# A change to a kernel

A Trainium2 kernel in raw Bass. Each change is traced through the code before it is run; then its result is given, and at the end why.

## The inputs

The reference program's inputs, by name, type and shape:

~~~text
x: float32 [64, 128, 256]
ctx_1024: float32 [64, 128, 256]
L0_xattn_W_q: float32 [256, 256]
L0_xattn_b_q: float32 [256]
L0_xattn_W_k: float32 [256, 256]
L0_xattn_b_k: float32 [256]
L0_xattn_W_v: float32 [256, 256]
L0_xattn_b_v: float32 [256]
L0_xattn_W_out: float32 [256, 256]
L0_xattn_b_out: float32 [256]
L0_ffn_W1: float32 [8, 256, 1024]
L0_ffn_b1: float32 [8, 1024]
L0_ffn_W2: float32 [8, 512, 256]
L0_ffn_b2: float32 [8, 256]
L0_ffn_Wr: float32 [256, 8]
L0_ffn_br: float32 [8]
~~~

## The kernel

This version passes the check below. Parts that the changes do not touch are left out, as marked.

~~~python
import math
from contextlib import ExitStack
import concourse.bass as bass
from concourse import mybir
F32 = mybir.dt.float32
F32R = mybir.dt.float32r
BF16 = mybir.dt.bfloat16
I32 = mybir.dt.int32
U32 = mybir.dt.uint32
ALU = mybir.AluOpType
ACT = mybir.ActivationFunctionType
AX_X = mybir.AxisListType.X
P = 128
D = 256
KC = D // P
H = 16
DH = D // H
E = 8
TOPK = 2
F = 512
FC = F // P
EPS = 1e-5
SCALE = DH ** -0.5
GB = 4
LB = 8
HC = 4
NCH = H // HC
ROW = 272
TOK, GATE = D, D + 1
EB = 2 * P
ET = EB // P
C_ID, C_TRI, C_ONE, C_I8, C_BASE, C_THR, C_BLK, C_T8, C_P, C_PAR, C_END = 0, 128, 256, 384, 392, 400, 464, 608, 672, 673, 675
C_BQ, C_BK, C_BV, C_WR, C_ALL = 675, 677, 679, 681, 700
DT = 32
LG, RK, CN = D, D + 32, D + 96
# ... lines 36 to 56 stand in the diff
        return t * per + (per if done is None else done)
    def groups(t, per=1):
        return (t // GB + 1) * per
    def pairs(t, per=1):
        return (t // 2 + 1) * per
# ... lines 62 to 80 stand in the diff
        def sb(name, shape, dt):
            return ctx.enter_context(nc.sbuf_tensor(name, shape, dt))
        def overlaid(name, first, second):
            pair, need = [], 0
            for tiles in (first, second):
                with ExitStack() as part:
                    pair.append([part.enter_context(nc.sbuf_tensor(*tile)) for tile in tiles])
                need = max(need, sum(math.prod(shape[1:]) for _, shape, _ in tiles))
            sb(name, [P, need], F32)
            return pair
        bank = [ctx.enter_context(nc.psum_tensor(f"bank{i}", [P, 512], F32)) for i in range(8)]
        (w_in, x_in, c_in, xn, t_hi, t_lo, w_hi3, w_lo3), (w2l, w2h, xh, xl, yg) = overlaid(
            "inputs_then_w2",
            [("w_in", [P, 4, KC, D], F32), ("x_in", [P, LB, D], F32), ("ctx_T", [P, 2, KC, GB * P], F32), ("xn", [P, LB, D], F32),
             ("t_hi", [P, 2, 4, GB * P], F32R), ("t_lo", [P, 2, 4, GB * P], F32R),
             ("w_hi", [P, 3, KC, D], F32R), ("w_lo", [P, 3, KC, D], F32R)],
            [("w2_lo", [P, E * FC * D], F32R), ("w2_hi", [P, E * FC * D], F32R),
             ("block_T_hi", [P, 2, KC, EB], F32R), ("block_T_lo", [P, 2, KC, EB], F32R), ("y_gated", [P, 2, ET, D], F32)])
        (qT0, qT1, kT, va, pT, nmr), (w1r1, w1h1, w1l1, ah, al, sa, ac, b2g) = overlaid(
            "heads_then_blocks",
            [("q_T0", [P, 3, GB * P], F32), ("q_T1", [P, 2, GB * P], F32), ("k_T_by_parity", [P, 2, KC, 2, GB * P], F32),
             ("v_ones", [P, LB, H, 32], F32), ("probs_T", [P, NCH, 512], F32), ("minus_max_rows", [P, 2, HC * P], BF16)],
# ... lines 103 to 114 stand in the diff
        s_carry = sem("carry_added")
        bke = sb("bk_by_parity", [P, KC, 2], F32)
# ... lines 117 to 128 left out
        nm1 = sb("ln1_minus_mean", [P, 2], F32)
        nb1 = sb("ln1_shift", [P, 2, 2], F32)
# ... lines 131 to 144 stand in the diff
        ve2 = sb("ln2_var_eps", [P, 1], F32)
# ... lines 146 to 153 stand in the diff
        ixf = sb("top_idx_f", [P, GB, TOPK], F32)
        oh = sb("onehot", [P, GB, TOPK, E], F32)
# ... lines 156 to 184 left out
        s_top = sem("top_vals_done"); s_ix = sem("top_idx_done"); s_ixf = sem("top_idx_f_done"); s_oh = sem("onehot_done")
        s_mask = sem("mask_done"); s_gd = sem("gate_diff_done"); s_ge = sem("gate_exp_done")
        s_gden = sem("gate_den_done"); s_g1 = sem("gate1_done"); s_g2 = sem("gate2_done"); s_gg = sem("gates_oh_done")
        s_rk = sem("rank_done"); s_tp = sem("rank_read"); s_dsel = sem("dest_sel_done"); s_dstf = sem("dest_f_done")
        s_route = sem("routing_done"); s_zero = sem("v_zeroed"); s_zro = sem("zeros_set"); s_ones = sem("ones_set"); s_sc = sem("rows_scattered"); s_free = sem("row_buffers_free")
        b1r = sb("b1_rows", [E * 2 * FC, P], F32)
# ... lines 191 to 208 stand in the diff
        w1h0 = sb("w1_hi0", [P, KC, 2 * F], F32R)
        w1l0 = sb("w1_lo0", [P, KC, 2 * F], F32R)
        w1r, w1h, w1l = (w1r0, w1r1), (w1h0, w1h1), (w1l0, w1l1)
# ... lines 212 to 217 stand in the diff
        s_w2 = [sem(f"w2_expert{e}_loaded") for e in range(E)]; s_w2h = sem("w2_hi_done"); s_w2l = sem("w2_lo_done"); s_w2lp = sem("w2_lo_by_pool")
        s_pad = sem("idle_rows_ready"); s_pd = sem("idle_rows_stored")
        s_ld = [sem(f"block_loaded{k}") for k in range(2)]
        s_w1 = [[sem(f"block_w1_part{c}_loaded{k}") for c in range(KC)] for k in range(2)]; s_w1h = sem("block_w1_hi"); s_w1l = sem("block_w1_lo")
        s_meta = sem("block_meta_read"); s_bT = sem("block_T_done"); s_bh = sem("block_hi_done"); s_bl = sem("block_lo_done")
# ... lines 223 to 228 stand in the diff
            def load_x(t):
                if real(t - LB):
                    sp.wait_ge(s_xn, count(t - LB))
                sp.dma_start(x_in[:, t % LB, :], x[t]).then_inc(s_ldx[t % LB], 16)
# ... lines 233 to 249 left out
            def slot(t):
                if real(t - 3):
                    sp.wait_ge(s_x2, count(t - 3))
                    sp.dma_start(out[(t - 3) * P:(t - 2) * P, :], x2[:, (t - 3) % 2, :]).then_inc(s_x2d[(t - 3) % 2], 16)
                if real(t - 1):
                    if real(t - 3):
                        sp.wait_ge(s_xb, count(t - 3))
                    sp.dma_start(xres[:, (t - 1) % 2, :], x[t - 1]).then_inc(s_ldr[(t - 1) % 2], 16)
                if real(t + 14):
                    load_x(t + 14)
                if t % GB == 0 and real(t + 3 * GB):
                    load_c(t // GB + 3)
                if real(t):
                    sp.wait_ge(s_mT, count(t))
                    for part in range(2):
# ... lines 265 to 271 stand in the diff
                sp.dma_start(xb[:, u % 2], xs[bass.ds(r, EB), :].rearrange("(t p) c -> p t c", p=P)).then_inc(s_ld[u % 2], 16)
            def load_w1(i, u):
                e = sp.value_load(tab[0:1, 0, bass.ds(blk(i, u), 1)], min_val=0, max_val=E - 1)
                for c in range(KC):
                    if has(i, u - 2):
                        sp.wait_ge(s_w1h, upto(i, u - 2, KC, c + 1))
# ... lines 278 to 299 stand in the diff
                    sp.wait_ge(s_free, EARLY)
                    load_rows(0, 0)
                    load_rows(0, 1)
                if t == NB:
                    sp.wait_ge(s_pv, count(NB - 1, NCH))
                    load_w1(0, 1)
            before()
            for t in range(NB + 1):
                slot(t)
                prepare(t)
# ... lines 310 to 316 stand in the diff
            def split3(dst, a_hi, a_lo, b_hi, b_lo):
                n = len(a_hi)
                for c in range(n):
                    mm(dst, a_hi[c], b_hi[c], start=(c == 0), stop=False)
                    mm(dst, a_hi[c], b_lo[c], start=False, stop=False)
                    last = mm(dst, a_lo[c], b_hi[c], start=False, stop=(c == n - 1))
                return last
            def to_T(t, bk):
                pe.wait_ge(s_xn, count(t))
                for c in range(KC):
                    last = nc.tensor.transpose(bk[:, c * P:(c + 1) * P], xn[:, t % LB, c * P:(c + 1) * P], ident)
# ... lines 328 to 452 left out
            def slot(t):
# ... lines 454 to 494 left out
                if real(t - 1):
                    pv(t - 1, 2)
# ... lines 497 to 509 stand in the diff
                    at = side * F + (HM * half + m) * P
                    dst = bk[:, m * EB:(m + 1) * EB]
                    for c in range(KC):
                        mm(dst, w1h[k][:, c, at:at + P], xh[:, k, c, :], start=(c == 0), stop=False)
                        mm(dst, w1h[k][:, c, at:at + P], xl[:, k, c, :], start=False, stop=False)
                        last = mm(dst, w1l[k][:, c, at:at + P], xh[:, k, c, :], start=False, stop=(c == KC - 1))
                return last
# ... lines 517 to 523 stand in the diff
                        h, l = (a[:, u % 2, c, t * P:(t + 1) * P] for a in (ah, al))
                        at = e * (FC * D) + c * D
                        mm(dst, h, w2h[:, bass.ds(at, D)], start=(c == 0), stop=False)
                        mm(dst, h, w2l[:, bass.ds(at, D)], start=False, stop=False)
                        last = mm(dst, l, w2h[:, bass.ds(at, D)], start=False, stop=(c == FC - 1))
# ... lines 529 to 539 stand in the diff
                    pe.wait_ge(s_ac, upto(i, u - 1, FC, HM * (half + 1)))
# ... lines 541 to 559 stand in the diff
                if t == 56:
                    pe.wait_ge(s_b1l, 16)
                    pe.wait_ge(s_xl, NB)
                    nc.tensor.transpose(bank[6][:, 0:E * 2 * FC], b1r[:], ident[0:E * 2 * FC, 0:E * 2 * FC]).then_inc(s_b1t, 1)
# ... lines 564 to 566 left out
            for k in range(GB + 1):
                if k == 0:
# ... lines 569 to 576 stand in the diff
                q, par = t % GB, (t // GB) % 2
# ... lines 578 to 586 left out
            def qk_out(g, o, bk):
# ... lines 588 to 593 left out
                if o < 2:
                    dst = qT0[:, g % 3, :] if o == 0 else qT1[:, g % 2, :]
# ... lines 596 to 712 left out
            def x_hi(i, u):
                act.wait_ge(s_bT, upto(i, u))
                if has(i, u - 2):
                    act.wait_ge(s_g, upto(i, u - 2, 2))
                nc.scalar.activation(xh[:, u % 2].rearrange("p c n -> p (c n)"), bank[5][:, :], ACT.Copy).then_inc(s_bh, 1)
            def silu(i, u, half):
                act.wait_ge(s_a, upto(i, u, 2, half + 1))
                act.wait_ge(s_meta, upto(i, u))
                for m in range(HM):
# ... lines 722 to 724 left out
                    nc.scalar.activation(sa[:, c, :], bank[2 * half][:, m * EB:(m + 1) * EB], ACT.Silu,
                                         bias=b1c[:, u % 2, c:c + 1]).then_inc(s_sa, 1)
            def gated_bias(i, u):
# ... lines 728 to 733 left out
                for t in range(ET):
                    nc.scalar.activation(b2g[:, u % 2, t, :], b2r[:, bass.ds(e * D, D)], ACT.Copy,
                                         scale=gt[:, u % U, t:t + 1]).then_inc(s_bg, 1)
            def act_hi(i, u, half):
                act.wait_ge(s_ac, upto(i, u, FC, HM * (half + 1)))
                if has(i, u - 2):
# ... lines 740 to 745 stand in the diff
                silu(0, 0, 1)
                x_hi(0, 1)
# ... lines 748 to 751 left out
            def expert_slot(i, u):
                if has(i, u + 1):
                    w1_hi(i, u + 1)
                silu(i, u, 0)
# ... lines 756 to 762 stand in the diff
                if 56 <= t < 60:
# ... lines 764 to 766 left out
                    for e in range(2 * (t - 56), 2 * (t - 55)):
                        act.dma_start(w2l[:, e * FC * D:(e + 1) * FC * D].bitcast(F32).rearrange("p (c n) -> p c n", c=FC),
# ... lines 769 to 776 stand in the diff
                prepare(t)
            slot(NB + 1)
# ... lines 779 to 782 left out
            for k in range(GB + 1, GB + 3):
                expert_slot(k // U, k % U)
            act.wait_ge(s_prow, 1)
# ... lines 786 to 792 stand in the diff
            def ln1_stats(t):
# ... lines 794 to 1070 left out
            def meta(i, u):
                dve.wait_ge(s_ld[u % 2], upto2(i, u))
                if has(i, u - U):
                    dve.wait_ge(s_add, upto(i, u - U, 16 * ET))
                V.tensor_copy(tk[:, u % U, :], xb[:, u % 2, :, TOK].bitcast(I32))
                e = dve.value_load(tab[0:1, 0, bass.ds(blk(i, u), 1)], min_val=0, max_val=E - 1)
                for t in range(ET):
                    V.tensor_copy(gt[:, u % U, t:t + 1], xb[:, u % 2, t, bass.ds(e + GATE, 1)])
                V.tensor_copy(b1c[:, u % 2, :], b1T[:, bass.ds(e * (2 * FC), 2 * FC)]).then_inc(s_meta, 1)
            def x_lo(i, u):
                dve.wait_ge(s_bh, upto(i, u))
                V.tensor_tensor(xl[:, u % 2].rearrange("p c n -> p (c n)"), bank[5][:, :],
                                xh[:, u % 2].rearrange("p c n -> p (c n)").bitcast(F32), ALU.subtract).then_inc(s_bl, 1)
            def mult(i, u, half):
# ... lines 1085 to 1097 left out
            def gate(i, u):
                dve.wait_ge(s_meta, upto(i, u))
                dve.wait_ge(s_bg, upto(i, u, ET))
                if has(i, u - 2):
                    dve.wait_ge(s_add, upto(i, u - 2, 16 * ET))
                for t in range(ET):
# ... lines 1104 to 1109 stand in the diff
                ins.then_inc(s_t, 1)
# ... lines 1111 to 1120 stand in the diff
                step(V.tensor_tensor(scr, consts[:, C_T8:C_T8 + E * E].rearrange("p (e k) -> p e k", e=E),
                                     src.rearrange("p (o k) -> p o k", o=1).to_broadcast([P, E, E]), ALU.mult))
# ... lines 1123 to 1181 stand in the diff
                last_routing(between)
                w1_lo(0, 1)
# ... lines 1184 to 1186 left out
                act_lo(0, 0, 1)
            def expert_slot(i, u, between=None):
# ... lines 1189 to 1204 stand in the diff
                    early_blocks()
                if t == 55:
# ... lines 1207 to 1229 left out
            last_sums(NB + 1)
            first_slot(NB + 1)
# ... lines 1232 to 1242 stand in the diff
            def rstd(s_ve, s_pr, s_done, n, ve, mean, half, minus, rstd, shift):
                pool.wait_ge(s_ve, n)
                G.tensor_tensor(minus, zero[:, 0:half], mean, ALU.subtract).then_inc(s_pr, 1)
                G.tensor_tensor(rstd, ve, mhalf[:, 0:half], ALU.pow).then_inc(s_pr, 1)
# ... lines 1247 to 1260 left out
            def scatter(t):
                for k in range(TOPK):
                    G.indirect_dma_start(out=xs[:, :],
                                         out_offset=bass.IndirectOffsetOnAxis(
# ... lines 1265 to 1286 left out
            def slot(t):
# ... lines 1288 to 1307 left out
                if real(t - 2):
# ... lines 1309 to 1311 left out
                    G.tensor_tensor(cl[:], cT[:], ch[:].bitcast(F32), ALU.subtract).then_inc(s_cl, 1)
                if t % 2 == 1 and real(t + 11):
                    rstd1(t + 11)
# ... lines 1315 to 1326 stand in the diff
                    at = (2 * e + half) * FC * D // 2
                    sl = slice(at, at + FC * D // 2)
                    G.tensor_tensor(w2l[:, sl], w2l[:, sl].bitcast(F32), w2h[:, sl].bitcast(F32), ALU.subtract).then_inc(s_w2lp, 1)
# ... lines 1330 to 1342 left out
            for b in range(NB - GB, NB):
                k = GB - 1 + b - (NB - GB)
# ... lines 1345 to 1358 stand in the diff
    c[:, C_TRI:C_TRI + P] = r[:, None] < r[None, :]
# ... lines 1360 to 1366 stand in the diff
    c[:, C_P] = r
# ... lines 1368 to 1370 left out
def kernel(**inputs):
# ... lines 1372 to 1375 left out
    arrays, args = {}, []
    NB = inputs["x"].shape[0]
    full = {n: _np.asarray(inputs[n]) for n in inputs}
    by_pair = _np.arange(D).reshape(NCH, KC, 2 * DH).transpose(1, 0, 2).reshape(-1)
    for n in ("L0_xattn_W_q", "L0_xattn_W_k", "L0_xattn_b_q", "L0_xattn_b_k"):
        full[n] = full[n][by_pair]
# ... lines 1382 to 1388 left out
    laid["constants"] = _np.concatenate([shape_constants(NB), *columns, router, spare], axis=1)
# ... lines 1390 to 1396 stand in the diff
~~~

## The check

Each version is built for the chip and then run in the instruction-level simulator with its race detector on. The run must end, and the outputs must be finite and agree with the reference within bounds. A version can fail by a data race, a semaphore race, a deadlock, NaN or inf, wrong values, a read of memory that it has not written, or a refusal by the build. The simulator fills memory that was never written with NaN and refuses most reads of bytes that still belong to an earlier tile. The race detector takes semaphore waits and drains, with what follows from them, as order. Queue order serves between TensorE's matmuls and transposes, except in the row-tile case below; on another engine it does not order a compute instruction's write after an earlier compute instruction's read, whatever the distance. It also counts as data races, when nothing orders them, two engines on one PSUM bank and 32-partition quadrant, reads included; two matmuls from different row tiles of one tiling mode into one bank and quadrant; and two Pool instructions in which different Q7 cores both read or both write the same 16 partitions, the cores being counted from each operand's start partition. A wait on an engine's compute instruction covers its earlier compute instructions. Most reads of SBUF or PSUM bytes last written under another tensor's name are refused, padding included.

## Change 1, to the kernel above

~~~diff
--- before.py
+++ after.py
@@ -36,21 +36,23 @@
 M = 16
 def sizes(NB):
     T = NB * P
-    REG = T + EB
-    NBLK = (T * TOPK + E * (EB - 1)) // EB
-    return T, REG, NBLK
+    REG = T + P
+    NF = T * TOPK // EB - (E - 1)
+    NH = (T * TOPK - NF * EB + E * (P - 1)) // P
+    return T, REG, NF, NH
 def moe_layer(nc, x, ctxT, wqT, wkT, wvT, woT, bo, w1, b1, w2, b2, br, cst, out):
     NB = x.shape[0]
-    T, REG, NT = sizes(NB)
+    T, REG, NF, NH = sizes(NB)
     NI = NB // LB
     U = 4
-    NTURN = -(-NT // U)
-    NTH = T // EB
+    TURN0, LAST = M // U, NF // U
+    NTH = T // EB + 1
     HM = FC // 2
     EARLY = NB * 3 // 4
     assert NB % LB == 0 and NI >= 3 and M % U == 0 and EARLY % GB == 0
     assert (EARLY * P * TOPK - E * (EB - 1)) // EB >= M
-    xs = nc.dram_tensor("routed_rows", (E * REG + EB, ROW), F32, kind="Internal").ap()
+    assert NF == LAST * U + 1 and NH == 2 * (LAST - TURN0) + 1
+    xs = nc.dram_tensor("routed_rows", (E * REG + P, ROW), F32, kind="Internal").ap()
     def real(t):
         return 0 <= t < NB
     def count(t, per=1, done=None):
@@ -62,19 +64,44 @@
     def blk(i, u):
         return i * U + u
     def has(i, u):
-        return not isinstance(i, int) or 0 <= i * U + u < NT
+        return not isinstance(i, int) or 0 <= i * U + u < NF
     def upto(i, u, per=1, done=None):
         return i * (U * per) + (u * per + (per if done is None else done))
     def upto2(i, u):
         return i * (U // 2 * 16) + (u // 2 + 1) * 16
-    def turns(eng, slot, begun):
+    def half_behind(i, u):
+        if isinstance(i, int) and blk(i, u) < M:
+            return None
+        if isinstance(i, int) and i == LAST:
+            return 0
+        return u // 2 if u % 2 == 1 else None
+    def half_ahead(i, u):
+        if isinstance(i, int) and blk(i, u) <= M:
+            return None
+        return u // 2 - 1 if u % 2 == 0 else None
+    def block_ahead(i, w):
+        return 0 if isinstance(i, int) and i == LAST else 2 * w + 1
+    def half(i, w):
+        return i * 2 + (w - 2 * TURN0)
+    def has_half(i, w):
+        return not isinstance(i, int) or half(i, w) >= 0
+    def half_upto(i, w, per=1, done=None):
+        return i * (2 * per) + ((w - 2 * TURN0) * per + (per if done is None else done))
+    def turn(slot, half_slot, i):
+        for w in range(2):
+            slot(i, 2 * w)
+            slot(i, 2 * w + 1)
+            half_slot(i, w)
+    def turns(eng, slot, half_slot, begun, unrolled=0):
         for b in range(begun, M):
             slot(b // U, b % U)
-        with eng.Fori(M // U, NTURN - 1) as i:
-            for u in range(U):
-                slot(i, u)
-        for u in range(NT - U * (NTURN - 1)):
-            slot(NTURN - 1, u)
+        turn(slot, half_slot, TURN0)
+        with eng.Fori(TURN0 + 1, LAST - unrolled) as i:
+            turn(slot, half_slot, i)
+        for i in range(LAST - unrolled, LAST):
+            turn(slot, half_slot, i)
+        slot(LAST, 0)
+        half_slot(LAST, 0)
     with ExitStack() as ctx:
         def sem(name):
             return ctx.enter_context(nc.semaphore(name))
@@ -103,12 +130,18 @@
             [("w1_raw1", [P, KC, 2 * F], F32), ("w1_hi1", [P, KC, 2 * F], F32R), ("w1_lo1", [P, KC, 2 * F], F32R),
              ("act_hi", [P, 2, FC, EB], F32R), ("act_lo", [P, 2, FC, EB], F32R), ("silu_a", [P, FC, EB], F32),
              ("act", [P, FC, EB], F32), ("block_b2_gated", [P, 2, ET, D], F32)])
+        (xr, ct, cn, cT, ch, cl, nT, wo_hi, wo_lo, xrb), (hw1, hxb, hxT, hsa, hac, hah, hal, hb2, hyg) = overlaid(
+            "rows_then_halves",
+            [("rows", [P, LB, ROW], F32), ("ctx_by_token", [P, NCH, P // DT, DT], F32), ("ctx_norm", [P, KC, P // DT, 2, DH], F32),
+             ("ctx_norm_T", [P, KC, P], F32), ("ctxT_hi", [P, KC, P], F32R), ("ctxT_lo", [P, KC, P], F32R),
+             ("xn2_T", [P, KC, P], F32), ("w_out_hi", [P, KC, D], F32R), ("w_out_lo", [P, KC, D], F32R), ("x_res_bo", [P, 2, D], F32)],
+            [("half_w1", [P, KC, 2 * F], F32), ("half_rows", [P, ROW], F32), ("half_T", [P, KC, P], F32),
+             ("half_silu_a", [P, FC, P], F32), ("half_act", [P, FC, P], F32), ("half_act_hi", [P, FC, P], F32R),
+             ("half_act_lo", [P, FC, P], F32R), ("half_b2_gated", [P, D], F32), ("half_y_gated", [P, D], F32)])
         consts = sb("consts", [P, C_ALL], F32)
         cm = sb("routed_before", [P, GB + 1, E], BF16)
         ones_bf = sb("ones_bf", [P, P], BF16)
         ident = consts[:, C_ID:C_ID + P]
-        wo_hi = sb("w_out_hi", [P, KC, D], F32R)
-        wo_lo = sb("w_out_lo", [P, KC, D], F32R)
         w_hi = [w_hi3[:, n] for n in range(3)] + [wo_hi[:]]
         w_lo = [w_lo3[:, n] for n in range(3)] + [wo_lo[:]]
         s_const = sem("const_loaded")
@@ -131,14 +164,8 @@
         mx = sb("row_max", [P, 2, H], F32)
         nm = sb("minus_max", [P, 2, H], BF16)
         nmT = sb("minus_max_T", [2 * H, 2, P], BF16)
-        ct = sb("ctx_by_token", [P, NCH, P // DT, DT], F32)
         rs = sb("recip_sum", [P, NCH, P // DT], F32)
-        cn = sb("ctx_norm", [P, KC, P // DT, 2, DH], F32)
-        cT = sb("ctx_norm_T", [P, KC, P], F32)
-        ch = sb("ctxT_hi", [P, KC, P], F32R)
-        cl = sb("ctxT_lo", [P, KC, P], F32R)
         xres = sb("x_res", [P, 2, D], F32)
-        xrb = sb("x_res_bo", [P, 2, D], F32)
         x2 = sb("x2", [P, 2, D], F32)
         st2 = sb("ln2_stats", [P, 6], F32)
         mv2 = sb("ln2_mean_var", [P, 2, 2], F32)
@@ -146,8 +173,6 @@
         rs2 = sb("ln2_rstd", [P, 2], F32)
         nm2 = sb("ln2_minus_mean", [P, 2], F32)
         nb2 = sb("ln2_shift", [P, 2], F32)
-        xr = sb("rows", [P, LB, ROW], F32)
-        nT = sb("xn2_T", [P, KC, P], F32)
         lg = sb("logits", [P, LB, E], F32)
         mx8 = sb("top_vals", [P, GB, 8], F32)
         ix8 = sb("top_idx", [P, GB, 8], U32)
@@ -191,18 +216,21 @@
         b1T = sb("b1_columns", [P, E * 2 * FC], F32)
         b1c = sb("block_b1", [P, 2, 2 * FC], F32)
         b2r = sb("b2_rows", [P, E * D], F32)
-        scratch = sb("table_scratch", [P, (E + 2) * NT], F32)
+        scratch = sb("table_scratch", [P, (E + 2) * NF], F32)
         cnt = sb("counts", [P, E], F32)
         nbk = sb("blocks_of", [P, E], F32)
         incl = sb("blocks_upto", [P, E], F32)
         flat = scratch[0:1, :]
         full = sb("full_blocks_of", [P, E], F32)
         part = sb("early_blocks_of", [P, E + 1], F32)
+        taken = sb("full_blocks_upto_halves", [P, E + 1], F32)
+        rest = sb("rows_in_halves", [P, E], F32)
         skip = sb("rows_skipped", [P, E], F32)
         from0 = sb("early_rows_of_first", [P, 1], F32)
-        pad_t = sb("idle_rows", [P, ET, ROW], F32)
+        pad_t = sb("idle_rows", [P, ROW], F32)
         pad = pad_t[:]
-        tab = sb("tables", [1, 2, NT], I32)
+        tab = sb("tables", [1, 2, NF], I32)
+        htab = sb("half_tables", [1, 2, NH], I32)
         prow = sb("idle_at", [1, E], I32)
         prf = sb("idle_at_f", [1, E], F32)
         w1r0 = sb("w1_raw0", [P, KC, 2 * F], F32)
@@ -212,6 +240,9 @@
         xb = sb("block_rows", [P, 2, ET, ROW], F32)
         tk = sb("block_tokens", [P, U, ET], I32)
         gt = sb("block_gates", [P, U, ET], F32)
+        htk = sb("half_tokens", [P, 2], I32)
+        hgt = sb("half_gates", [P, 2], F32)
+        hb1 = sb("half_b1", [P, 2, 2 * FC], F32)
         s_cnt = sem("counts_summed"); s_cr = sem("counts_read"); s_padz = sem("idle_zeroed"); s_dum = sem("spare_rows_stored"); s_t = sem("table_step"); s_tab = sem("tables_done"); s_prow = sem("idle_rows_placed")
         s_b2 = sem("b2_rows_loaded"); s_bg = sem("block_b2_gated")
         s_b1l = sem("b1_rows_loaded"); s_b1t = sem("b1_transposed"); s_b1 = sem("b1_columns_copied")
@@ -223,6 +254,9 @@
         s_a = sem("up_a_done"); s_g = sem("up_g_done"); s_sa = sem("silu_done"); s_ac = sem("act_done")
         s_ah = sem("act_hi_done"); s_al = sem("act_lo_done"); s_y = sem("down_done"); s_yg = sem("y_gated_done")
         s_add = sem("rows_added"); s_turn = sem("add_turns")
+        s_hld = sem("half_loaded"); s_hw1 = sem("half_w1_loaded"); s_hmeta = sem("half_meta_read"); s_hT = sem("half_T_done"); s_hx = sem("half_T_copied")
+        s_ha = sem("half_up_a_done"); s_hg = sem("half_up_g_done"); s_hsa = sem("half_silu_done"); s_hac = sem("half_act_done"); s_hah = sem("half_act_hi_done")
+        s_hal = sem("half_act_lo_done"); s_hbg = sem("half_b2_gated_done"); s_hy = sem("half_down_done"); s_hyg = sem("half_y_gated_done"); s_hadd = sem("half_rows_added")
         block = ctx.enter_context(nc.Block())
         @block.sync
         def _(sp):
@@ -265,7 +299,7 @@
                         sp.dma_start(nmr[part:part + 97:32, t % 2, :],
                                      nmT[H * part:H * (part + 1), t % 2, :]).then_inc(s_mrow[t % 2], 16)
             def load_rows(i, u):
-                r = sp.value_load(tab[0:1, 1, bass.ds(blk(i, u), 1)], min_val=0, max_val=E * REG)
+                r = sp.value_load(tab[0:1, 1, bass.ds(blk(i, u), 1)], min_val=0, max_val=E * REG - EB)
                 if has(i, u - 2):
                     sp.wait_ge(s_bT, upto(i, u - 2))
                     sp.wait_ge(s_meta, upto(i, u - 2))
@@ -278,22 +312,44 @@
                         sp.wait_ge(s_w1l, upto(i, u - 2, KC, c + 1))
                     sp.dma_start(w1r[u % 2][:, c, :], w1.rearrange("e k n -> (e k) n")[bass.ds(e * D + c * P, P), :]
                                  ).then_inc(s_w1[u % 2][c], 16)
+            def load_half_rows(i, w):
+                if isinstance(i, int) and half(i, w) == 0:
+                    sp.wait_ge(s_tab, 3)
+                r = sp.value_load(htab[0:1, 1, bass.ds(half(i, w), 1)], min_val=0, max_val=E * REG)
+                if has_half(i, w - 1):
+                    sp.wait_ge(s_hT, half_upto(i, w - 1))
+                    sp.wait_ge(s_hmeta, half_upto(i, w - 1))
+                sp.dma_start(hxb[:], xs[bass.ds(r, P), :]).then_inc(s_hld, 16)
+            def load_half_w1(i, w):
+                e = sp.value_load(htab[0:1, 0, bass.ds(half(i, w), 1)], min_val=0, max_val=E - 1)
+                if has_half(i, w - 1):
+                    sp.wait_ge(s_hg, half_upto(i, w - 1))
+                for c in range(KC):
+                    sp.dma_start(hw1[:, c, :], w1.rearrange("e k n -> (e k) n")[bass.ds(e * D + c * P, P), :]).then_inc(s_hw1, 16)
             def expert_slot(i, u):
                 if has(i, u + 2):
                     if isinstance(i, int) and blk(i, u + 2) == M:
                         sp.wait_ge(s_tab, 2)
                         sp.wait_ge(s_sc, 16 * TOPK * NB)
                         sp.wait_ge(s_pd, 16 * E)
+                h = u // 2 if u % 2 == 0 and not (isinstance(i, int) and i < TURN0) else None
+                if h is not None:
+                    load_half_rows(i, h)
+                if has(i, u + 2):
                     load_w1(i, u + 2)
                     load_rows(i, u + 2)
+                if h is not None:
+                    load_half_w1(i, h)
+            def half_slot(i, w):
+                pass
             def prepare(t):
                 if t == 50:
                     sp.dma_start(b1r[:], b1.rearrange("e (m p) -> (e m) p", p=P)).then_inc(s_b1l, 16)
                     sp.dma_start(b2r[:], b2.rearrange("e n -> (e n)").rearrange("(o n) -> o n", o=1).to_broadcast([P, E * D])).then_inc(s_b2, 16)
                 if t == 60:
                     sp.wait_ge(s_pad, 1)
-                    sp.dma_start(xs[E * REG:E * REG + EB, :].rearrange("(t p) c -> p t c", p=P), pad).then_inc(s_dum, 16)
-                    sp.dma_start(out[T:T + EB, :].rearrange("(t p) c -> p t c", p=P), pad[:, :, 0:D]).then_inc(s_dum, 16)
+                    sp.dma_start(xs[E * REG:E * REG + P, :], pad).then_inc(s_dum, 16)
+                    sp.dma_start(out[T:T + P, :], pad[:, 0:D]).then_inc(s_dum, 16)
                     sp.wait_ge(s_tab, 1)
                     load_w1(0, 0)
                 if t == 62:
@@ -310,7 +366,7 @@
             for k in range(GB + 1):
                 slot(NB + 1 + k)
                 expert_slot(k // U, k % U)
-            turns(sp, expert_slot, GB + 1)
+            turns(sp, expert_slot, half_slot, GB + 1, unrolled=1)
         @block.tensor
         def _(pe):
             mm = nc.tensor.matmul
@@ -497,13 +553,21 @@
                     pv(t - 1, 3)
             def rows_T(i, u):
                 pe.wait_ge(s_ld[u % 2], upto2(i, u))
-                if has(i, u - 1):
+                if half_ahead(i, u) is not None:
+                    pe.wait_ge(s_hx, half_upto(i, half_ahead(i, u)))
+                elif has(i, u - 1):
                     pe.wait_ge(s_bl, upto(i, u - 1))
                 for c in range(KC):
                     for t in range(ET):
                         last = nc.tensor.transpose(bank[5][:, c * EB + t * P:c * EB + (t + 1) * P],
                                                    xb[:, u % 2, t, c * P:(c + 1) * P], ident)
                 last.then_inc(s_bT, 1)
+            def half_rows_T(i, w):
+                pe.wait_ge(s_hld, half_upto(i, w, 16))
+                pe.wait_ge(s_bl, upto(i, block_ahead(i, w)))
+                for c in range(KC):
+                    last = nc.tensor.transpose(bank[5][:, c * P:(c + 1) * P], hxb[:, c * P:(c + 1) * P], ident)
+                last.then_inc(s_hT, 1)
             def up(i, u, bk, half, side):
                 k = u % 2
                 for m in range(HM):
@@ -517,7 +581,9 @@
             def down(i, u, e):
                 pe.wait_ge(s_al, upto(i, u, 2))
                 for t in range(ET):
-                    if has(i, u - 1):
+                    if t == 0 and half_ahead(i, u) is not None:
+                        pe.wait_ge(s_hyg, half_upto(i, half_ahead(i, u)))
+                    elif has(i, u - 1):
                         pe.wait_ge(s_yg, upto(i, u - 1, ET, t + 1))
                     dst = bank[6 + t][:, 0:D]
                     for c in range(FC):
@@ -529,11 +595,45 @@
                     last.then_inc(s_y, 1)
             def expert(i, u):
                 return pe.value_load(tab[0:1, 0, bass.ds(blk(i, u), 1)], min_val=0, max_val=E - 1)
+            def half_expert(i, w):
+                return pe.value_load(htab[0:1, 0, bass.ds(half(i, w), 1)], min_val=0, max_val=E - 1)
+            def half_up(dst, side):
+                for m in range(FC):
+                    at = side * F + m * P
+                    for c in range(KC):
+                        last = mm(dst[:, m * P:(m + 1) * P], hw1[:, c, at:at + P], hxT[:, c, :], start=(c == 0), stop=(c == KC - 1))
+                return last
+            def half_down(i, w, e):
+                pe.wait_ge(s_hal, half_upto(i, w))
+                pe.wait_ge(s_yg, upto(i, block_ahead(i, w), ET, 1))
+                dst = bank[6][:, 0:D]
+                for c in range(FC):
+                    at = e * (FC * D) + c * D
+                    mm(dst, hah[:, c, :], w2h[:, bass.ds(at, D)], start=(c == 0), stop=False)
+                    mm(dst, hah[:, c, :], w2l[:, bass.ds(at, D)], start=False, stop=False)
+                    last = mm(dst, hal[:, c, :], w2h[:, bass.ds(at, D)], start=False, stop=(c == FC - 1))
+                last.then_inc(s_hy, 1)
+            def half_slot(i, w):
+                u = block_ahead(i, w)
+                pe.wait_ge(s_hx, half_upto(i, w))
+                pe.wait_ge(s_hw1, half_upto(i, w, 16 * KC))
+                pe.wait_ge(s_sa, upto(i, u, FC, HM))
+                half_up(bank[0], 0).then_inc(s_ha, 1)
+                if has(i, u + 1):
+                    rows_T(i, u + 1)
+                if has_half(i, w - 1):
+                    pe.wait_ge(s_hac, half_upto(i, w - 1, FC))
+                else:
+                    pe.wait_ge(s_cr, 2)
+                half_up(bank[4], 1).then_inc(s_hg, 1)
+                down(i, u, expert(i, u))
             def up_half(i, u, half):
                 if half == 0:
                     pe.wait_ge(s_bl, upto(i, u))
                     pe.wait_ge(s_w1l, upto(i, u, KC))
-                if has(i, u - 1):
+                if half == 0 and half_ahead(i, u) is not None:
+                    pe.wait_ge(s_hsa, half_upto(i, half_ahead(i, u), FC))
+                elif has(i, u - 1):
                     pe.wait_ge(s_sa, upto(i, u - 1, FC, HM * (half + 1)))
                 up(i, u, bank[2 * half], half, 0).then_inc(s_a, 1)
                 if has(i, u - 1):
@@ -541,19 +641,21 @@
                 up(i, u, bank[2 * half + 1], half, 1).then_inc(s_g, 1)
             def expert_slot(i, u, between=None):
                 up_half(i, u, 0)
-                if has(i, u + 1):
+                if half_behind(i, u) is not None:
+                    half_rows_T(i, half_behind(i, u))
+                elif has(i, u + 1):
                     rows_T(i, u + 1)
                 if between is not None:
                     ranks_and_logits(between)
                 up_half(i, u, 1)
-                if has(i, u - 1):
+                if half_ahead(i, u) is not None:
+                    half_down(i, half_ahead(i, u), half_expert(i, half_ahead(i, u)))
+                elif has(i, u - 1):
                     if isinstance(i, int) and blk(i, u) == 1:
                         pe.wait_ge(s_w2l, E // 2)
                         pe.wait_ge(s_w2lp, E)
                         pe.wait_ge(s_x2, NB)
                     down(i, u - 1, expert(i, u - 1))
-            def last(i, u):
-                down(i, u - 1, expert(i, u - 1))
             before()
             for t in range(NB + 1):
                 slot(t)
@@ -569,8 +671,8 @@
                     keep_warm(8)
                 squares_and_out(NB + 1 + k)
                 expert_slot(k // U, k % U, NB + 1 + k)
-            turns(pe, expert_slot, GB + 1)
-            last(NTURN - 1, NT - U * (NTURN - 1))
+            turns(pe, expert_slot, half_slot, GB + 1)
+            half_down(LAST, 0, half_expert(LAST, 0))
         @block.scalar
         def _(act):
             def xT_hi(t, bk):
@@ -740,6 +842,37 @@
                     act.wait_ge(s_y, upto(i, u - 2, ET))
                 sl = slice(HM * half, HM * (half + 1))
                 nc.scalar.activation(ah[:, u % 2, sl, :], ac[:, sl, :], ACT.Copy).then_inc(s_ah, 1)
+            def half_x(i, w):
+                act.wait_ge(s_hT, half_upto(i, w))
+                if has_half(i, w - 1):
+                    act.wait_ge(s_hg, half_upto(i, w - 1))
+                nc.scalar.activation(hxT[:].rearrange("p c n -> p (c n)"), bank[5][:, 0:D], ACT.Copy).then_inc(s_hx, 1)
+            def half_silu(i, w):
+                act.wait_ge(s_ha, half_upto(i, w))
+                act.wait_ge(s_hmeta, half_upto(i, w))
+                for c in range(FC):
+                    if has_half(i, w - 1):
+                        act.wait_ge(s_hac, half_upto(i, w - 1, FC, c + 1))
+                    nc.scalar.activation(hsa[:, c, :], bank[0][:, c * P:(c + 1) * P], ACT.Silu,
+                                         bias=hb1[:, w % 2, c:c + 1]).then_inc(s_hsa, 1)
+            def half_bias(i, w):
+                act.wait_ge(s_hmeta, half_upto(i, w))
+                e = act.value_load(htab[0:1, 0, bass.ds(half(i, w), 1)], min_val=0, max_val=E - 1)
+                if has_half(i, w - 1):
+                    act.wait_ge(s_hyg, half_upto(i, w - 1))
+                nc.scalar.activation(hb2[:], b2r[:, bass.ds(e * D, D)], ACT.Copy, scale=hgt[:, w % 2:w % 2 + 1]).then_inc(s_hbg, 1)
+            def half_act_hi(i, w):
+                act.wait_ge(s_hac, half_upto(i, w, FC))
+                if has_half(i, w - 1):
+                    act.wait_ge(s_hy, half_upto(i, w - 1))
+                nc.scalar.activation(hah[:], hac[:], ACT.Copy).then_inc(s_hah, 1)
+            def half_slot(i, w):
+                u = block_ahead(i, w)
+                half_silu(i, w)
+                if has(i, u + 1):
+                    x_hi(i, u + 1)
+                half_bias(i, w)
+                half_act_hi(i, w)
             def first_slot():
                 silu(0, 0, 0)
                 w1_hi(0, 1)
@@ -756,7 +889,9 @@
                 act_hi(i, u, 0)
                 gated_bias(i, u)
                 silu(i, u, 1)
-                if has(i, u + 1):
+                if half_behind(i, u) is not None:
+                    half_x(i, half_behind(i, u))
+                elif has(i, u + 1):
                     x_hi(i, u + 1)
                 act_hi(i, u, 1)
             def prepare(t):
@@ -769,8 +904,8 @@
                                       w2[e].rearrange("(c p) n -> p c n", p=P)).then_inc(s_w2[e], 16)
             def idle_rows(experts):
                 for e in experts:
-                    r = act.value_load(prow[0:1, e:e + 1], min_val=0, max_val=E * REG - EB)
-                    act.dma_start(xs[bass.ds(r, EB), :].rearrange("(t p) c -> p t c", p=P), pad).then_inc(s_pd, 16)
+                    r = act.value_load(prow[0:1, e:e + 1], min_val=0, max_val=E * REG - P)
+                    act.dma_start(xs[bass.ds(r, P), :], pad).then_inc(s_pd, 16)
             before()
             for t in range(NB + 1):
                 slot(t)
@@ -786,7 +921,7 @@
             for k in range(GB + 3, GB + 3 + E // 2):
                 expert_slot(k // U, k % U)
                 idle_rows(range(2 * (k - GB - 3), 2 * (k - GB - 2)))
-            turns(act, expert_slot, GB + 3 + E // 2)
+            turns(act, expert_slot, half_slot, GB + 3 + E // 2)
         @block.vector
         def _(dve):
             V = nc.vector
@@ -1104,6 +1239,41 @@
                     dve.wait_ge(s_y, upto(i, u, ET, t + 1))
                     V.scalar_tensor_tensor(yg[:, u % 2, t, :], bank[6 + t][:, 0:D], gt[:, u % U, t:t + 1],
                                            b2g[:, u % 2, t, :], ALU.mult, ALU.add).then_inc(s_yg, 1)
+            def half_meta(i, w):
+                dve.wait_ge(s_hld, half_upto(i, w, 16))
+                if has_half(i, w - 2):
+                    dve.wait_ge(s_hadd, half_upto(i, w - 2, 16))
+                k = w % 2
+                V.tensor_copy(htk[:, k:k + 1], hxb[:, TOK:TOK + 1].bitcast(I32))
+                e = dve.value_load(htab[0:1, 0, bass.ds(half(i, w), 1)], min_val=0, max_val=E - 1)
+                V.tensor_copy(hgt[:, k:k + 1], hxb[:, bass.ds(e + GATE, 1)])
+                V.tensor_copy(hb1[:, k, :], b1T[:, bass.ds(e * (2 * FC), 2 * FC)]).then_inc(s_hmeta, 1)
+            def half_mult(i, w):
+                dve.wait_ge(s_hg, half_upto(i, w))
+                if has_half(i, w - 1):
+                    dve.wait_ge(s_hah, half_upto(i, w - 1))
+                for c in range(FC):
+                    dve.wait_ge(s_hsa, half_upto(i, w, FC, c + 1))
+                    V.scalar_tensor_tensor(hac[:, c, :], bank[4][:, c * P:(c + 1) * P], hb1[:, w % 2, FC + c:FC + c + 1],
+                                           hsa[:, c, :], ALU.add, ALU.mult).then_inc(s_hac, 1)
+            def half_act_lo(i, w):
+                dve.wait_ge(s_hah, half_upto(i, w))
+                V.tensor_tensor(hal[:], hac[:], hah[:].bitcast(F32), ALU.subtract).then_inc(s_hal, 1)
+            def half_gate(i, w):
+                dve.wait_ge(s_hmeta, half_upto(i, w))
+                dve.wait_ge(s_hbg, half_upto(i, w))
+                if has_half(i, w - 1):
+                    dve.wait_ge(s_hadd, half_upto(i, w - 1, 16))
+                dve.wait_ge(s_hy, half_upto(i, w))
+                V.scalar_tensor_tensor(hyg[:], bank[6][:, 0:D], hgt[:, w % 2:w % 2 + 1], hb2[:], ALU.mult, ALU.add).then_inc(s_hyg, 1)
+            def half_slot(i, w):
+                u = block_ahead(i, w)
+                if has(i, u + 1):
+                    meta(i, u + 1)
+                    x_lo(i, u + 1)
+                half_mult(i, w)
+                half_act_lo(i, w)
+                gate(i, u)
             steps = [0]
             def step(ins):
                 steps[0] += 1
@@ -1111,10 +1281,10 @@
                 dve.wait_ge(s_t, steps[0])
             def over_blocks(ap, n):
                 return ap.rearrange("p (o e) -> p o e", o=1).to_broadcast([1, n, E])
-            def thresholds(op):
+            def thresholds(op, rows):
                 scr = scratch[:, 0:E * NTH].rearrange("p (e k) -> p e k", e=E)
                 step(V.tensor_tensor(scr, consts[:, C_THR:C_THR + NTH].rearrange("p (o k) -> p o k", o=1).to_broadcast([P, E, NTH]),
-                                     cnt[:].rearrange("p (e o) -> p e o", o=1).to_broadcast([P, E, NTH]), op))
+                                     rows[:].rearrange("p (e o) -> p e o", o=1).to_broadcast([P, E, NTH]), op))
                 return scr
             def sums_upto(dst, src):
                 scr = scratch[:, 0:E * E].rearrange("p (e k) -> p e k", e=E)
@@ -1123,59 +1293,80 @@
                 step(V.tensor_reduce(dst, scr, AX_X, ALU.add))
             def owners(n):
                 scr = flat[:, 0:n * E].rearrange("p (b e) -> p b e", e=E)
-                ej = flat[:, E * NT:E * NT + n]
+                ej = flat[:, E * NF:E * NF + n]
                 step(V.tensor_tensor(scr, consts[0:1, C_BLK:C_BLK + n].rearrange("p (b o) -> p b o", o=1).to_broadcast([1, n, E]),
                                      over_blocks(incl[0:1, :], n), ALU.is_ge))
                 step(V.tensor_reduce(ej, scr, AX_X, ALU.add))
-            def starts(n, at, shift):
+            def starts(n, rows, first, owner, start):
                 scr = flat[:, 0:n * E].rearrange("p (b e) -> p b e", e=E)
-                ej, st = (flat[:, (E + k) * NT:(E + k) * NT + n] for k in range(2))
+                ej, st = (flat[:, (E + k) * NF:(E + k) * NF + n] for k in range(2))
                 step(V.tensor_tensor(scr, scr, over_blocks(skip[0:1, :], n), ALU.mult))
                 step(V.tensor_reduce(st, scr, AX_X, ALU.add))
-                step(V.scalar_tensor_tensor(st, consts[0:1, C_BLK:C_BLK + n], float(EB), st, ALU.mult, ALU.add))
-                if shift:
-                    step(V.tensor_scalar(st, st, from0[0:1, :], None, ALU.add))
-                step(V.tensor_scalar(tab[:, 1, at:at + n], st, float(E * REG), None, ALU.min))
-                step(V.tensor_scalar(tab[:, 0, at:at + n], ej, float(E - 1), None, ALU.min))
+                step(V.scalar_tensor_tensor(st, consts[0:1, C_BLK:C_BLK + n], float(rows), st, ALU.mult, ALU.add))
+                if first is not None:
+                    step(V.tensor_scalar(st, st, first, None, ALU.add))
+                step(V.tensor_scalar(start, st, float(E * REG), None, ALU.min))
+                step(V.tensor_scalar(owner, ej, float(E - 1), None, ALU.min))
+            def shares(dst, blocks, n):
+                step(V.tensor_tensor(skip[:], incl[:], blocks, ALU.subtract))
+                step(V.tensor_scalar(skip[:], skip[:], -1.0, float(n), ALU.mult, ALU.add))
+                step(V.scalar_tensor_tensor(dst, skip[:], 0.0, blocks, ALU.max, ALU.min))
+            def full_blocks(dst):
+                step(V.tensor_reduce(dst, thresholds(ALU.is_le, cnt), AX_X, ALU.add))
+                step(V.tensor_scalar(dst, dst, -1.0, None, ALU.add))
             def early_blocks():
-                step(V.tensor_reduce(full[:], thresholds(ALU.is_le), AX_X, ALU.add))
-                step(V.tensor_scalar(full[:], full[:], -1.0, None, ALU.add))
+                full_blocks(full[:])
                 sums_upto(incl[:], full[:])
             def early_shares():
-                step(V.tensor_tensor(skip[:], incl[:], full[:], ALU.subtract))
-                step(V.tensor_scalar(skip[:], skip[:], -1.0, float(M), ALU.mult, ALU.add))
                 step(V.memset(part[:, E:E + 1], 0.0))
-                step(V.scalar_tensor_tensor(part[:, 0:E], skip[:], 0.0, full[:], ALU.max, ALU.min))
+                shares(part[:, 0:E], full[:], M)
                 step(V.tensor_scalar(from0[:], part[:, 0:1], float(EB), None, ALU.mult))
                 sums_upto(incl[:], part[:, 0:E])
             def early_owners():
                 step(V.tensor_scalar(skip[:], part[:, 0:E], -float(EB), float(REG), ALU.mult, ALU.add))
                 owners(M)
             def early_starts():
-                starts(M, 0, False)
+                starts(M, EB, None, tab[:, 0, 0:M], tab[:, 1, 0:M])
                 dve.sem_inc(s_tab, 1)
             def late_counts():
                 step(V.tensor_tensor(prf[:], cnt[0:1, :], consts[0:1, C_BASE:C_BASE + E], ALU.add))
                 step(V.tensor_copy(prow[:], prf[:]))
                 dve.sem_inc(s_prow, 1)
-                step(V.tensor_reduce(nbk[:], thresholds(ALU.is_lt), AX_X, ALU.add))
-                step(V.tensor_tensor(nbk[:], nbk[:], part[:, 0:E], ALU.subtract))
+                full_blocks(full[:])
+                step(V.tensor_tensor(full[:], full[:], part[:, 0:E], ALU.subtract))
             def late_shares():
+                sums_upto(incl[:], full[:])
+                shares(nbk[:], full[:], NF - M)
                 sums_upto(incl[:], nbk[:])
+            def late_owners():
                 step(V.tensor_tensor(skip[:], part[:, 1:E + 1], part[:, 0:E], ALU.subtract))
                 step(V.tensor_tensor(skip[:], skip[:], nbk[:], ALU.subtract))
                 step(V.tensor_scalar(skip[:], skip[:], float(EB), float(REG), ALU.mult, ALU.add))
-            def late_owners():
-                owners(NT - M)
+                owners(NF - M)
             def late_starts():
-                starts(NT - M, M, True)
+                starts(NF - M, EB, from0[0:1, :], tab[:, 0, M:NF], tab[:, 1, M:NF])
+                dve.sem_inc(s_tab, 1)
+            def half_counts():
+                step(V.memset(taken[:, E:E + 1], 0.0))
+                step(V.tensor_tensor(taken[:, 0:E], part[:, 0:E], nbk[:], ALU.add))
+                step(V.scalar_tensor_tensor(rest[:], taken[:, 0:E], -float(EB), cnt[:], ALU.mult, ALU.add))
+                step(V.tensor_scalar(rest[:], rest[:], float(EB // P), None, ALU.mult))
+                step(V.tensor_reduce(nbk[:], thresholds(ALU.is_lt, rest), AX_X, ALU.add))
+            def half_shares():
+                sums_upto(incl[:], nbk[:])
+                step(V.tensor_tensor(skip[:], taken[:, 1:E + 1], taken[:, 0:E], ALU.subtract))
+                step(V.scalar_tensor_tensor(skip[:], skip[:], float(EB // P), nbk[:], ALU.mult, ALU.subtract))
+                step(V.tensor_scalar(skip[:], skip[:], float(P), float(REG), ALU.mult, ALU.add))
+                step(V.tensor_scalar(from0[:], taken[:, 0:1], float(EB), None, ALU.mult))
+            def half_owners():
+                owners(NH)
+            def half_starts():
+                starts(NH, P, from0[0:1, :], htab[:, 0, :], htab[:, 1, :])
                 dve.sem_inc(s_tab, 1)
             def idle_tile():
                 V.memset(pad, 0.0).then_inc(s_padz, 1)
                 dve.wait_ge(s_padz, 1)
-                for t in range(ET):
-                    last = V.tensor_scalar(pad[:, t, TOK:TOK + 1].bitcast(I32), consts[:, C_P:C_P + 1], float(T + t * P), None, ALU.add)
-                last.then_inc(s_pad, 1)
+                V.tensor_scalar(pad[:, TOK:TOK + 1].bitcast(I32), consts[:, C_P:C_P + 1], float(T), None, ALU.add).then_inc(s_pad, 1)
             def first_slot(between):
                 mult(0, 0, 0)
                 meta(0, 1)
@@ -1189,16 +1380,20 @@
                 if has(i, u + 1):
                     w1_lo(i, u + 1)
                 mult(i, u, 0)
-                if has(i, u + 1):
+                if half_behind(i, u) is not None:
+                    half_meta(i, half_behind(i, u))
+                elif has(i, u + 1):
                     meta(i, u + 1)
                 if between is not None:
                     last_routing(between)
                 act_lo(i, u, 0)
                 mult(i, u, 1)
-                if has(i, u + 1):
+                if half_behind(i, u) is None and has(i, u + 1):
                     x_lo(i, u + 1)
                 act_lo(i, u, 1)
-                if has(i, u - 1):
+                if half_ahead(i, u) is not None:
+                    half_gate(i, half_ahead(i, u))
+                elif has(i, u - 1):
                     gate(i, u - 1)
             def prepare(t):
                 if t == 54:
@@ -1232,11 +1427,12 @@
             for k in range(1, GB + 1):
                 last_sums(NB + 1 + k)
                 expert_slot(k // U, k % U, NB + 1 + k)
-            for k, late in enumerate((late_counts, late_shares, late_owners, late_starts), GB + 1):
+            for k, late in enumerate((late_counts, late_shares, late_owners, late_starts,
+                                      half_counts, half_shares, half_owners, half_starts), GB + 1):
                 expert_slot(k // U, k % U)
                 late()
-            turns(dve, expert_slot, GB + 5)
-            gate(NTURN - 1, NT - U * (NTURN - 1) - 1)
+            turns(dve, expert_slot, half_slot, GB + 9)
+            half_gate(LAST, 0)
         @block.gpsimd
         def _(pool):
             G = nc.gpsimd
@@ -1315,12 +1511,21 @@
             def expert_slot(i, u):
                 for t in range(ET):
                     pool.wait_ge(s_yg, upto(i, u, ET, t + 1))
-                    if t == 0 and has(i, u - 1):
+                    if t == 0 and half_ahead(i, u) is not None:
+                        pool.wait_ge(s_hadd, half_upto(i, half_ahead(i, u), 16))
+                    elif t == 0 and has(i, u - 1):
                         pool.wait_ge(s_add, upto(i, u - 1, 16 * ET))
                     pool.sem_inc(s_turn, 1)
                     nc.gpsimd.indirect_dma_start(out=out[:, :],
                                                  out_offset=bass.IndirectOffsetOnAxis(ap=tk[:, u % U, t:t + 1], axis=0),
                                                  in_=yg[:, u % 2, t, :], in_offset=None, compute_op=ALU.add).then_inc(s_add, 16)
+            def half_slot(i, w):
+                pool.wait_ge(s_hyg, half_upto(i, w))
+                pool.wait_ge(s_add, upto(i, block_ahead(i, w), 16 * ET))
+                pool.sem_inc(s_turn, 1)
+                nc.gpsimd.indirect_dma_start(out=out[:, :],
+                                             out_offset=bass.IndirectOffsetOnAxis(ap=htk[:, w % 2:w % 2 + 1], axis=0),
+                                             in_=hyg[:], in_offset=None, compute_op=ALU.add).then_inc(s_hadd, 16)
             def w2_lo(e):
                 pool.wait_ge(s_w2h, e + 1)
                 for half in range(2):
@@ -1345,14 +1550,15 @@
                 expert_slot(k // U, k % U)
                 pool.wait_ge(s_route, NB // GB)
                 scatter(b)
-            turns(pool, expert_slot, 2 * GB - 1)
-            pool.wait_ge(s_add, 16 * ET * NT)
+            turns(pool, expert_slot, half_slot, 2 * GB - 1)
+            pool.wait_ge(s_add, 16 * ET * NF)
+            pool.wait_ge(s_hadd, 16 * NH)
 _INS = ["x", "ctx_1024", "L0_xattn_W_q", "L0_xattn_W_k", "L0_xattn_W_v", "L0_xattn_W_out", "L0_xattn_b_out",
         "L0_ffn_W1", "L0_ffn_b1", "L0_ffn_W2", "L0_ffn_b2", "L0_ffn_br"]
 _TRANSPOSED = ("L0_xattn_W_q", "L0_xattn_W_k", "L0_xattn_W_v", "L0_xattn_W_out")
 def shape_constants(NB):
     import numpy as np
-    T, REG, NBLK = sizes(NB)
+    T, REG = sizes(NB)[:2]
     c = np.zeros((P, C_END), np.float32)
     r = np.arange(P)
     c[:, C_ID:C_ID + P] = np.eye(P)
@@ -1360,7 +1566,7 @@
     c[:, C_ONE:C_ONE + P] = 1
     c[:, C_I8:C_I8 + E] = np.arange(E)
     c[:, C_BASE:C_BASE + E] = np.arange(E) * REG
-    c[:, C_THR:C_THR + NB // ET] = np.arange(NB // ET) * EB
+    c[:, C_THR:C_THR + NB // ET + 1] = np.arange(NB // ET + 1) * EB
     c[:, C_BLK:C_BLK + 144] = np.arange(144)
     e = np.arange(E)
     c[:, C_T8:C_T8 + E * E] = (e[None, :] <= e[:, None]).reshape(-1)
@@ -1390,7 +1596,7 @@
     for name, a in laid.items():
         arrays[f"in_{name}"] = a
         args.append(nc.dram_tensor(f"in_{name}", a.shape, mybir.dt.from_np(a.dtype), kind="ExternalInput").ap())
-    args.append(nc.dram_tensor("out_rows", (NB * P + EB, D), F32, kind="ExternalOutput").ap())
+    args.append(nc.dram_tensor("out_rows", (NB * P + P, D), F32, kind="ExternalOutput").ap())
     moe_layer(nc, *args)
     r = _run(nc, [arrays], core_ids=[0])
     return r.results[0]["out_rows"][:NB * P].reshape(NB, P, D)
~~~

### Trace

1. Hunks in order.
- `sizes`: REG = T+P, NF full blocks of 256 rows, NH halves of 128; `xs` shrinks to E*REG+P rows.
- Index helpers, `turn`, `turns(..., unrolled)`.
- Overlay `rows_then_halves`: ten moved tiles, then nine `half_*` tiles.
- Smaller `scratch`, `tab`, `pad`; new `taken`, `rest`, `htab`, `htk`, `hgt`, `hb1`; fifteen semaphores.
- SP: half loads, smaller spare stores. PE: banks 0, 4, 5, 6 for halves. ACT: `half_x`, `half_silu`, `half_bias`, `half_act_hi`.
- DVE: half stages and new tables. Pool: one half add. Host: 33 thresholds, output of T+P rows.

2. Sizes. The stages at t = 50 to 62 fit NB = 64, taken here. T = 8192, NF = 64-7 = 57, NH = (16384-14592+1016)//128 = 21. LAST = 14, and both new asserts hold: 57 = 14*4+1, 21 = 2*10+1. Can full blocks fall short of 57? The sum of floors is at least (16384-2040)/256 = 56.03, so 57. The 1792 rows left need at most (1792+1016)/128, so 21 halves. Both closed.

3. Thresholds. `C_THR` gets 33 values in a field of 64. `is_le` over 0..32 counts floor(cnt/256)+1, and the -1 follows. For halves `rest` is doubled and `is_lt` gives ceil(rest/128). Scratch is 570 words: thresholds use 264, owners at most 328, `ej` 456..496, `st` 513..553. It fits.

4. Starts. For owner e the skips sum to e*REG + 256*(taken_e - taken_0) - 128*incl; `from0` adds 256*taken_0 and 128*b completes the address. Does an unused half land well? At e = E, `taken[:, E:E+1]` is 0, so the start is at least E*REG and clamps to E*REG, where P spare rows lie. `nbk` is read into `taken` before being overwritten, and `from0` changes only after `late_starts`. Full blocks hold real rows only, so `max_val=E * REG - EB` fits; a half overruns its rows by at most 127, and the idle store has 128.

5. Loop bounds. SP prefetches u+2, so symbolic i = 13, u = 3 would ask for block 57; `unrolled=1` makes i = 13 an integer and `has` refuses it. Others prefetch u+1: at 13,3 that is block 56, which exists. First turn i = 4: halves 0, 1. Middle i = 5: 2, 3. Last i = 14, w = 0: 20. `half_upto(i, -1)` at i = 5 gives 2, correct for half 1.

6. Overlay. In words: xr 0..2176, ct ..2688, cn ..2944, cT ..3200, ch ..3456, cl ..3712, nT ..3968, wo_hi ..4480, wo_lo ..4992, xrb ..5504. Second set: hw1 0..2048, hxb ..2320, hxT ..2576, hsa ..3088, hac ..3600, hah ..4112, hal ..4624, hb2 ..4880, hyg ..5136. The same bytes had their own place before, so there is no net growth; the small tables shrink.
Could a scatter still read xr when hw1 lands? SP waits `s_sc` at 16*TOPK*NB in slot 14, before slot 16. ct is finished before x2, and SP's output slots waited `s_x2`. The other tiles feed x2 or routing, upstream of these waits. All new tiles are written before they are read: the DMAs fill hw1 and hxb, FC chunks fill hsa and hac. Closed.

7. SP and its tables. Half 0 waits `s_tab` 3, raised after DVE slot 12; DVE needs no half load to get there. hxb reuse waits `s_hT` and `s_hmeta`; hw1 reuse waits `s_hg`. `s_hw1` expects 32 per half and the next pair is issued only after the former was consumed, so no partial increments from two halves mix, the danger the Trainium skill's DMA page describes. Idle and scattered rows are covered by `s_pd` and `s_sc`; any wait on `s_dum` is in lines left out.

8. PSUM bank 5. Slot 17: `half_rows_T(4,0)` waits `s_bl` for block 17; ACT copies, `s_hx`; `rows_T(4,2)` waits that `s_hx`. Block 20 uses `half_ahead(4,4)` = 1, the right half. Bank 0: `half_up` waits `s_sa` of block 17 at HM, and the next block waits `s_hsa` at FC. Bank 4: the first use waits `s_cr` 2, later uses wait all `s_hac` of the former half; its older users are partly left out.
Four groups share one bank: each finishes both c before the next m starts, so the Trainium skill's PSUM rule on `first_mm` clearing bits but not data leaves finished sums intact.

9. Bank 6. Order: down(16), down(17), half_down(0), down(18). `half_down` waits `s_yg` at t = 0 of block 17, and down(18) waits `s_hyg` for t = 0, while t = 1 keeps `s_yg` of block 17. At the end, slot(14,0) does half 19, `half_slot` does block 56, then `half_down(LAST, 0)`. Every half is taken once.

10. Cycle question, turn 4 after slot 17. PE: half_up on bank 0, `s_ha`; ACT half_silu, after which x_hi waits `s_bT`; PE transposes block 18 without waiting for that silu. DVE x_lo then follows `s_bh`. PE bank 4 gives `s_hg`; DVE half_mult; ACT half_bias and half_act_hi; DVE half_act_lo and gate(17). PE down(17) needs `s_al`, already given, and `s_yg` of 16, given in slot 17. SP's slot-18 waits concern block 18 and half 0, both ahead of it. No cycle.

11. Same-engine reuse on DVE, where queue order is not enough. hac: `half_act_lo(w-1)` reads, `half_mult(w)` writes. The wait is `dve.wait_ge(s_hy, ...)` in the intervening `half_gate(w-1)`, and PE reached `s_hy` only after `s_hal`. hb1 read by half_mult has no direct `s_hmeta` wait, but `s_hsa` follows ACT's wait on it. htk, hgt, hb1 slots return after `s_hadd` of w-2. hyg waits `s_hadd` of w-1.

12. ACT and PE reuse. hxT waits `s_hg`, hsa waits `s_hac`, hah waits `s_hy` (which follows both PE's read and DVE's), hb2 waits `s_hyg`; hal is written after `s_hah`, itself after `s_hy` of the former half. Operands: fp32 with fp32 in `half_up`, F32R in `half_down`, one PSUM input per DVE instruction, and GpSimd touches only SBUF and DRAM.

13. Adds to `out`. Pool goes 16, 17, half 0, 18: the half waits full `s_add` of 17, block 18 waits `s_hadd` of half 0. The idle tokens T+p are unique within one DMA, and their rows T..T+127 exist. The Trainium skill's rule that an accumulate must wait for the semaphore of an earlier DMA on the same bytes is kept. The final waits are 16*2*57 and 16*21, matching the issues.

14. Remaining. The total semaphore count cannot be formed, as declarations are left out; fifteen more is a risk. `half` is now a function name; printed inner uses are parameters or locals of their own functions.

15. Weighing. No fault is established. The riskiest access is the hw1/hxb load over xr and ct, closed by `sp.wait_ge(s_sc, 16 * TOPK * NB)` with the earlier `s_x2` waits; next is the hac rewrite, closed by `s_hy`. What remains is in left-out lines: older bank 4 users and the semaphore total. The forecast is a pass.

Verdict before the run: it passes the check (chance of passing: 78 in 100).

### Result

The version deadlocked.

~~~text
DeadlockException: Deadlock detected!
simulate(): machine quiescent with 6 timeline(s) still parked — deadlock:
  Core 0: PE waits for DVE, DVE waits for PE.
  The program has branches, so an instruction said to be still to come may never run.
  Core 0: PE is stuck at I-23978 (FusedRegOps, just before kernel.py:612): y_gated_done (Sem238) is 112 and must be >= 113. DVE I-21650 (TensorScalarPtr, kernel.py:1240) would add 1, but comes 9 instructions after I-21633, where DVE is stuck; 1 more instruction would add to it.
  Core 0: DVE is stuck at I-21633 (TensorScalarPtr, kernel.py:1268): half_down_done (Sem253) is 19 and must be >= 20. PE I-11879 (Matmult, kernel.py:614) would add 1, but comes 19 instructions after I-23978, where PE is stuck; 1 more instruction would add to it.
  Core 0: ACT is stuck at I-15920 (EventSemaphore, just before kernel.py:856): half_up_a_done (Sem246) is 20 and must be >= 21. PE I-11890 (Matmult, kernel.py:604) would add 1, but comes 28 instructions after I-23978, where PE is stuck.
  Core 0: SP is stuck at I-23634 (EventSemaphore, just after kernel.py:328): barrier_Pool_Activation_PE_DVE_SP_release (Sem97) is 0 and must be >= 1. PL I-23637 (EventSemaphore) would add 4, but comes 19 instructions after I-23595, where PL is stuck.
  Core 0: PL is stuck at I-23595 (RegisterAlu, just before kernel.py:1526): half_y_gated_done (Sem254) is 19 and must be >= 20. DVE I-21633 (TensorScalarPtr, kernel.py:1268) would add 1, but DVE is stuck at it; 1 more instruction would add to it.
~~~

## Trying a fix

PE waits for `y_gated_done` 113 with 112 present, just before the matmuls of `half_down`. In `expert_slot(14, 0)`, `half_ahead` is -1, so PE runs `half_down(14, -1)`, which is half 19. The change's `block_ahead` returns 0 for every `w` at `i == LAST`; the wait becomes `upto(14, 0, ET, 1)` = 14*8+1 = 113, the gate of block 56. That gate needs `down(14, 0)`, which PE issues later, in `half_slot`. DVE waits in `half_gate(14, -1)` for `half_down_done` 20, has 19, and reaches `gate(14, 0)` only afterwards: a cycle. Half 19 follows block 55, so the count must be 111. A repair must give -1 for `w = -1` and keep 0 for `w = 0`. Mending `block_ahead` does both; its other callers pass only `w = 0` at `LAST`.

~~~diff
--- before.py
+++ after.py
@@ -81,5 +81,5 @@
         return u // 2 - 1 if u % 2 == 0 else None
     def block_ahead(i, w):
-        return 0 if isinstance(i, int) and i == LAST else 2 * w + 1
+        return 0 if isinstance(i, int) and i == LAST and w == 0 else 2 * w + 1
     def half(i, w):
         return i * 2 + (w - 2 * TURN0)
~~~

`half_down(14, -1)` now waits for 111, already passed at 112, and gives `half_down_done` 20, which releases DVE and then Pool. Bank 6 stays protected: the wait covers the gate's read of block 55 at t = 0. For half 20, `block_ahead(14, 0)` is still 0, and `gate(14, 0)` precedes `half_gate(14, 0)`. No tile or semaphore is added. What remains is a fault in the last half or in the compared values, hidden until now. Chance of passing: 88 in 100.

The patched version passed the check.

The pass confirms that the turn-14 cycle is gone and that no later fault fails the check; it tests no input beyond the check's, and the patched version was not run on a chip. The patch cures the fault: the wait falls to the count of the block just before half 19, which bank 6 needs. Nothing of the change is given up.

## Why change 1 failed

The rule that decides the case: a wait may count only increments that can be issued before its own engine has to move on. `half_down` needs the gate of the block before its half, since that gate is the last reader of bank 6 there; a later block's gate needs work that PE issues after the wait.

Before the change, `down` waited for `upto(i, u - 1, ET, t + 1)`, always the previous block and with no special case for the last turn. So the wait could not run ahead of PE's own order.

A chip would hang too (not run): the cycle lies in the code's own semaphore waits.

The trace in hindsight. Step 9 went wrong. It states "`half_down` waits `s_yg` at t = 0 of block 17" for the first half, then passes the end with "slot(14,0) does half 19", without evaluating that call's wait. Its "Every half is taken once" fails there too: PE never gets past that wait, so halves 19 and 20 are not finished.

Step 5 tried `w = -1` only through `half_upto` at i = 5, where `block_ahead` would take its other branch. Step 10 ends "No cycle" after following turn 4 alone; that does not hold for turn 14. Step 15's "No fault is established" falls with them, and so does its "What remains is in left-out lines": the fault stands in printed lines.

The sizes, table bounds and overlay offsets of steps 2, 3 and 6 hold, and the patched version needed no change there.

To carry over. When a change adds an index helper with a special case for the last trip, evaluate it for every argument its callers pass there, including a carried-over -1, and compare each resulting wait value with the increments that can come while the engine stands at that wait.
